# A change to a kernel

A Trainium2 kernel in raw Bass. Each change is traced through the code before it is run; then its result is given, and at the end why.

## The inputs

From the reference program:

~~~python
kernel_name = 'mk_seq_postln_d2_jaxref_r8_4fcd9f'
~~~

The reference program's inputs, by name, type and shape:

~~~text
L0_attn_x: float32 [4, 512, 128]
L0_attn_W_qkv: float32 [384, 128]
L0_attn_W_out: float32 [128, 128]
L0_ffn_shared_w1: float32 [512, 128]
L0_ffn_shared_w2: float32 [128, 512]
L0_ffn_experts_w1: float32 [8, 512, 128]
L0_ffn_experts_w2: float32 [8, 128, 512]
L0_ffn_gate_w: float32 [8, 128]
L1_attn_norm_w: float32 [128]
L1_attn_W_in: float32 [128, 512]
L1_attn_conv_w: float32 [256, 1, 4]
L1_attn_W_x: float32 [256, 96]
L1_attn_W_dt: float32 [64, 256]
L1_attn_b_dt: float32 [256]
L1_attn_A_log: float32 [256, 16]
L1_attn_D_param: float32 [256]
L1_attn_W_out: float32 [256, 128]
L1_ffn_w_router: float32 [128, 8]
L1_ffn_w_gate: float32 [8, 128, 512]
L1_ffn_w_up: float32 [8, 128, 512]
L1_ffn_w_down: float32 [8, 512, 128]
L1_ffn_ws_gate: float32 [128, 512]
L1_ffn_ws_up: float32 [128, 512]
L1_ffn_ws_down: float32 [512, 128]
~~~

## The kernel

This version passes the check below. Parts that the changes do not touch are left out, as marked.

~~~python
import numpy as np
import concourse.bass as bass
from concourse import mybir
from contextlib import ExitStack, contextmanager
F32 = mybir.dt.float32
BF16 = mybir.dt.bfloat16
I32 = mybir.dt.int32
U32 = mybir.dt.uint32
ALU = mybir.AluOpType
ACT = mybir.ActivationFunctionType
AXX = mybir.AxisListType.X
ds = bass.ds
P = 128
D = 128
NB = 4
S = 512
QT = S // P
T = NB * S
NT = T // P
NE = 8
HID = 512
HB = HID // P
ROUTED = (2 * T + NE * (P - 1)) // P
SLOTS = NT + ROUTED
ROWS = ROUTED * P
CLEAR = 3
XW = D + 2
BACK = 4 * T
EI = 256
EH = EI // P
NS = 16
KC = 4
DTR = 64
BC = 2 * NS
LN_EPS = 1e-5
RMS_EPS = 1e-6
SCALE = float(D) ** -0.5
NEVER = -3.0e38
class Steps:
    def __init__(self, eng, sem):
        self.eng, self.sem, self.n, self.marks = eng, sem, 0, 0
    def mark(self, ins):
        ins.then_inc(self.sem, 1)
        self.n = self.n + 1
        self.marks += 1
    def link(self, ins):
        self.mark(ins)
        self.eng.wait_ge(self.sem, self.n)
    @contextmanager
    def loop(self, lo, hi, per):
        base, before = self.n, self.marks
        with self.eng.Fori(0, hi - lo) as i:
            self.n = base + i * per
            yield i + lo
            assert self.marks - before == per, (self.marks - before, per)
        self.n = base + (hi - lo) * per
class Share:
    def __init__(self, sem, base):
        self.sem, self.base = sem, base
    def at(self, n):
        return self.sem, n + self.base
def build(nc, a, out):
    ctx = ExitStack()
    with ctx:
        def sb(name, shape, dt=F32):
            return ctx.enter_context(nc.sbuf_tensor(name, shape, dt))
        def sem(name):
            return ctx.enter_context(nc.semaphore(name))
        xs = [nc.dram_tensor(f"xs{l}", (ROWS, XW), F32).ap() for l in range(2)]
        xn_rows = nc.dram_tensor("xn_rows", (T, D), F32).ap()
        y_shared = nc.dram_tensor("y_shared", (T, D), F32).ap()
        y_choice = nc.dram_tensor("y_choice", (2 * T, D), F32).ap()
        x_all = sb("x_all", [P, NT * XW])
        ident = sb("ident", [P, P])
        ones = sb("ones", [P, P])
        before = sb("before", [P, P])
        wq = sb("wq", [P, D]); wk = sb("wk", [P, D]); wv = sb("wv", [P, D]); woT = sb("woT", [P, D])
        wqk = sb("wqk", [P, D]); wvo = sb("wvo", [P, D])
        gate = [sb(f"gate{l}", [P, NE]) for l in range(2)]
        w1 = sb("w1", [P, (NE + 1) * HID])
        w2 = sb("w2", [P, (NE + 1) * HID])
# ... lines 82 to 90 left out
        b_dt = sb("b_dt", [P, EH])
        a_log = sb("a_log", [P, EH * NS])
        a_neg = sb("a_neg", [P, EH * NS])
        d_par = sb("d_par", [P, EH])
        w_out = sb("w_out", [P, EH, D])
        diag = sb("diag", [P, EH * KC, P])
        sel = sb("sel", [3 * BC, BC * P], BF16)
        normed = sb("normed", [P, QT, D])
        normT = sb("normT", [P, S])
        pre = sb("pre", [P, QT, D])
        stats = sb("stats", [P, QT, 6])
        stats_n = sb("stats_n", [P, QT])
        mv = sb("mv", [P, QT, 2])
# ... lines 104 to 132 left out
        def area(at, *shape):
            n = int(np.prod(shape))
            v = work[:, at:at + n]
            if len(shape) == 2:
                v = v.rearrange("p (a b) -> p a b", a=shape[0])
            return v
# ... lines 139 to 157 left out
        res = area(9472, S)
        dA = [area(9984 + 1024 * k, EH, S) for k in range(2)]
        st, hc = ([wide[:, (2 * j + k) * EH * S:(2 * j + k + 1) * EH * S].rearrange("p (h t) -> p h t", h=EH)
                   for k in range(2)] for j in range(2))
        def halves_in(w, at):
            return w[:, at:at + EH * S].rearrange("p (h t) -> p h t", h=EH)
        dbu = [halves_in(w1, k * EH * S) for k in range(2)]
        yg = halves_in(w1, 2 * EH * S); one_w = halves_in(w1, 3 * EH * S)
        cc = [w2[:, k * S:(k + 1) * S] for k in range(2)]
        dts = w2[0:DTR, 2 * S:3 * S]
        hc += [halves_in(w2, (4 + k * EH) * S) for k in range(2)]
        d_diag = [wq, wk]
        hi = sb("hi", [3 * BC, S], BF16); mid = sb("mid", [3 * BC, S], BF16)
        parts = sb("parts", [3 * BC, S], BF16)
        ps = ctx.enter_context(nc.psum_tensor("ps", [P, 8, 512], F32))
        def bank(k, n=512):
            return ps[:, k, 0:n]
        def tile_of(ap, t):
            return ap[:, ds(t * D, D)]
        def x_tile(t):
            return x_all[:, ds(t * XW, D)]
        def x_seq(b):
            return x_all[:, ds(b * QT * XW, QT * XW)].rearrange("p (q w) -> p q w", w=XW)[:, :, 0:D]
        def tiles(ap):
            return ap.rearrange("p (q d) -> p q d", d=D)
        def layers(name, per_layer):
            s = sem(name)
            return [Share(s, l * per_layer) for l in range(2)]
        def fills(k):
            return (SLOTS - k + 3) // 4
        ld_x = sem("ld_x"); ld_gate = sem("ld_gate"); ld_att = sem("ld_att"); ld_f0 = sem("ld_f0"); ld_f1 = sem("ld_f1"); ld_ss = sem("ld_ss")
        zero_set = sem("zero_set"); xs_zeroed = sem("xs_zeroed")
        consts = sem("consts"); diag_set = sem("diag_set")
# ... lines 191 to 197 left out
        normed_set = layers("normed_set", NB); kept = layers("kept", NB)
        xs_stored = layers("xs_stored", 16 * NB)
# ... lines 200 to 222 left out
        a_set = sem("a_set"); ssq_set = sem("ssq_set"); rms_set = sem("rms_set"); xn_set = sem("xn_set")
        xn_ps = sem("xn_ps"); xnT_set = sem("xnT_set"); xi_ps = sem("xi_ps"); z_ps = sem("z_ps"); xi_set = sem("xi_set")
        conv_ps = sem("conv_ps"); conv_th = sem("conv_th"); z_th = sem("z_th"); xa_set = sem("xa_set")
        zs_set = sem("zs_set"); dtl_ps = sem("dtl_ps"); bc_ps = sem("bc_ps"); dts_set = sem("dts_set"); hi_set = sem("hi_set")
        parts_set = sem("parts_set"); dl_ps = sem("dl_ps"); soft_abs = sem("soft_abs"); soft_exp = sem("soft_exp")
        soft_ln = sem("soft_ln"); soft_fix = sem("soft_fix"); du_set = sem("du_set"); delta_set = sem("delta_set")
        b_ps = sem("b_ps"); c_ps = sem("c_ps"); dA_set = sem("dA_set"); cc_set = sem("cc_set")
        dbu_set = sem("dbu_set"); st_set = sem("st_set"); hc_set = sem("hc_set"); y_sum = sem("y_sum")
        yg_set = sem("yg_set"); o_ps = sem("o_ps"); o_added = sem("o_added")
        block = ctx.enter_context(nc.Block())
        LOOP_LO = NT + 4 + 1
        LOOP_TRIPS = (SLOTS - 2 - LOOP_LO) // 4
        COUNT_STEP, EGAP_STEP = -1, 1
        def slot_steps(loop, step):
            for i in range(-2, LOOP_LO):
                step(0, i)
            with loop as m:
                for k in range(4):
                    step(m, LOOP_LO + k)
            for i in range(LOOP_LO + 4 * LOOP_TRIPS, SLOTS + 1):
                step(0, i)
        before_ps, tiles_ps = (ps[:, 0, P + k * NT * NE:P + (k + 1) * NT * NE] for k in range(2))
        GROUPS = (((0, 1), (1, NB)), ((0, NB // 2), (NB // 2, NB)))
        def valid(i, n=SLOTS):
            return not isinstance(i, int) or 0 <= i < n
        ROUTE_STEPS = 9
        def wait_pos(eng, s, value):
            if isinstance(value, int) and value <= 0:
                return
            eng.wait_ge(*s.at(value))
        @block.sync
        def _(sp):
            def load_seq(b):
                if not isinstance(b, int):
                    sp.wait_ge(xbT_ps, b)
                sp.dma_start(xb, a["x"][ds(b * S, S), :].rearrange("(q p) d -> p q d", p=P)).then_inc(xb_loaded, 16)
            def load_weights(done, *pairs):
                for dst, name in pairs:
                    sp.dma_start(dst[:], a[name]).then_inc(done, 16)
            load_seq(0)
            load_weights(ld_att, (wq, "wq"), (wk, "wk"), (wv, "wv"), (woT, "woT"))
            load_weights(ld_gate, (gate[0], "gate0"), (gate[1], "gate1"))
            sp.dma_start(x_all[:].rearrange("p (t w) -> p t w", w=XW)[:, :, 0:D],
                         a["x"].rearrange("(t p) d -> p t d", p=P)).then_inc(ld_x, 16)
            with sp.Fori(1, NB) as b:
                load_seq(b)
            load_weights(ld_ss, (norm_w, "norm_w"), (w_in, "w_in"), (conv, "conv"), (w_dtl, "w_dtl"), (w_bc3, "w_bc3"),
                         (w_dt, "w_dt"), (b_dt, "b_dt"), (a_log, "a_log"), (d_par, "d_par"), (w_out, "w_out"))
            def moe(l):
                def keep_rows(b):
                    sp.wait_ge(*normed_set[l].at(b + 1))
                    sp.dma_start(xn_rows[ds(b * S, S), :].rearrange("(q p) d -> p q d", p=P),
                                 normed[:, :, :]).then_inc(xs_stored[l].sem, 16)
                def load(i, k, rows, w):
                    if not isinstance(i, int) or i >= 4:
                        sp.wait_ge(*xT_set[l].at(i - 3))
                    sp.dma_start(xin[k % 4][:, 0:w], rows).then_inc(xin_loaded[l][k % 4].sem, 16)
                def load_own(i, k):
                    load(i, k, xn_rows[ds(i * P, P), :], D)
                def load_routed(i, k):
                    load(i, k, xs[l][ds((i - NT) * P, P), :], XW)
                with sp.Fori(0, NB - 1) as b:
                    keep_rows(b)
                sp.wait_ge(*xs_stored[l].at(16 * (NB - 1)))
                for i in range(4):
                    load_own(i, i)
                keep_rows(NB - 1)
                sp.wait_ge(*xs_stored[l].at(16 * NB))
                with sp.Fori(0, (NT - 4) // 4) as m:
                    for k in range(4):
                        load_own(m * 4 + (k + 4), k)
                sp.wait_ge(*scattered[l].at(16 * 2 * NT))
                trips = ROUTED // 4
                with sp.Fori(0, trips) as m:
                    for k in range(4):
                        load_routed(m * 4 + (NT + k), k)
                for i in range(NT + 4 * trips, SLOTS):
                    load_routed(i, i)
                for k in range(4):
                    sp.wait_ge(*ys_stored[l][k].at(16 * NT // 4))
                    sp.wait_ge(*ys_sent[l][k].at(16 * (fills(k) - NT // 4)))
                for b in range(NB):
                    if b >= 2:
                        sp.wait_ge(*gathered[l][b % 2].at(b // 2 * 48))
                    for dst, src in ((shared, y_shared[b * S:(b + 1) * S, :]), (y_k[0], y_choice[b * S:(b + 1) * S, :]),
                                     (y_k[1], y_choice[T + b * S:T + (b + 1) * S, :])):
                        sp.dma_start(tiles(dst[:, b * S:(b + 1) * S]), src.rearrange("(q p) d -> p q d", p=P))\
                            .then_inc(gathered[l][b % 2].sem, 16)
            moe(0)
            load_weights(ld_f1, (wg, "wg"), (wu, "wu"), (wd, "wd"))
            moe(1)
            with sp.Fori(0, NB) as b:
                sp.wait_ge(*layer_out[1].at(b + 1))
                sp.dma_start(out[ds(b * S, S), :].rearrange("(q p) d -> p q d", p=P),
                             x_seq(b)).then_inc(out_stored, 16)
            sp.wait_ge(out_stored, 16 * NB)
        @block.tensor
        def _(pe):
            mm_ = nc.tensor.matmul
            tr = nc.tensor.transpose
            pe.wait_ge(ld_att, 64)
            mm_(bank(5, P), wq[:, :], wk[:, :], start=True, stop=True).then_inc(w_ps, 1)
            mm_(bank(6, P), wv[:, :], woT[:, :], start=True, stop=True).then_inc(w_ps, 1)
            pe.wait_ge(consts, 4)
            pe.wait_ge(w_set, 2)
            def project(b):
# ... lines 329 to 332 left out
                pe.wait_ge(xbT_set, b + 1)
                mm_(bank(5), wqk[:, :], xbT, start=True, stop=True).then_inc(qm_ps, 1)
                for q in range(QT):
                    last = mm_(ps[:, 6, q * P:(q + 1) * P], xbT[:, q * P:(q + 1) * P], wvo[:, :], start=True, stop=True)
                last.then_inc(v_ps, 1)
            def router(l, b):
                pe.wait_ge(*normed_set[l].at(b + 1))
                for q in range(QT):
                    last = tr(ps[:, 5, q * P:(q + 1) * P], normed[:, q, :], ident[:, :])
# ... lines 342 to 348 left out
            def attend(b, first, final):
                pe.wait_ge(qmT_set, b + 1)
                for q in range(QT):
                    mm_(bank(q), qmT[:, q * P:(q + 1) * P], xbT, start=True, stop=True).then_inc(scores_ps, 1)
                pe.wait_ge(v_set, b + 1)
                if not final:
                    project(b + 1)
                def turn(q):
                    pe.wait_ge(probs_set, b * QT + (q + 1))
                    if q > 0 or not first:
                        pe.wait_ge(pT_set, b * QT + q)
                    for k in range(QT):
                        last = tr(ps[:, 7, k * P:(k + 1) * P], probs[:, q, k * P:(k + 1) * P], ident[:, :])
                    last.then_inc(pT_ps, 1)
                def context(q):
                    pe.wait_ge(pT_set, b * QT + (q + 1))
                    if q == 0 and not first:
                        pe.wait_ge(ctx_added, b)
                    for k in range(QT):
                        last = mm_(ps[:, 4, q * P:(q + 1) * P], pT[q % 2][:, k * P:(k + 1) * P],
                                   tile_of(v_all, b * QT + k), start=(k == 0), stop=(k == QT - 1))
                    last.then_inc(ctx_ps, 1)
# ... lines 371 to 388 left out
                def counts():
                    pe.wait_ge(*mask_set[l].at(1))
                    pe.wait_ge(*xT_set[l].at(COUNT_STEP + 2))
                    flat = mask[:, :, :].rearrange("p t e -> p (t e)")
                    mm_(before_ps, before[:, :], flat, start=True, stop=True)
                    mm_(tiles_ps, ones[:, :], flat, start=True, stop=True).then_inc(count_ps[l].sem, 1)
                    pe.wait_ge(*counts_taken[l].at(1))
# ... lines 396 to 447 left out
            pe.wait_ge(diag_set, EH * KC + EH)
            pe.wait_ge(consts, 5)
            pe.wait_ge(a_set, 2)
            def turn_xn(x):
                pe.wait_ge(xn_set, x + 1)
                for q in range(QT):
                    last = tr(ps[:, 5, q * P:(q + 1) * P], xn[:, q, :], ident[:, :])
                last.then_inc(xn_ps, 1)
            def project_x(x):
                pe.wait_ge(xnT_set, x + 1)
                for h in range(EH):
                    mm_(bank(5 - h), w_in[:, h * P:(h + 1) * P], xnT, start=True, stop=True).then_inc(xi_ps, 1)
            def convolve(x, h, taps):
                if taps[0] == 0:
                    pe.wait_ge(xi_set, x * EH + (h + 1))
                for k in taps:
                    last = mm_(bank(5 - h), diag[:, h * KC + k, :], xi[:, h, k:k + S], start=(k == 0), stop=(k == KC - 1))
                if taps[-1] == KC - 1:
                    last.then_inc(conv_ps, 1)
            def project_dt_low(x):
                pe.wait_ge(xa_set, x * EH + EH)
                for h in range(EH):
                    last = mm_(ps[0:DTR, 5, :], w_dtl[:, h, :], xa[:, h, :], start=(h == 0), stop=(h == EH - 1))
                last.then_inc(dtl_ps, 1)
            def project_dt(x):
                pe.wait_ge(dts_set, x + 1)
                for h in range(EH):
                    last = mm_(bank(4 + h), w_dt[:, h * P:(h + 1) * P], dts, start=True, stop=True)
                last.then_inc(dl_ps, 1)
            def project_bc(x):
                for h in range(EH):
                    last = mm_(ps[0:3 * BC, 3, :], w_bc3[:, h, :], xa[:, h, :], start=(h == 0), stop=(h == EH - 1))
                last.then_inc(bc_ps, 1)
            def project_z(b):
                pe.wait_ge(soft_abs, b + 1)
                for h in range(EH):
                    mm_(bank(3 + h), w_in[:, EI + h * P:EI + (h + 1) * P], xnT, start=True, stop=True).then_inc(z_ps, 1)
            def project_out(b):
                for q in range(QT):
                    for h in range(EH):
                        last = mm_(ps[:, 3, q * P:(q + 1) * P], yg[:, h, q * P:(q + 1) * P], w_out[:, h, :],
                                   start=(h == 0), stop=(h == EH - 1))
                last.then_inc(o_ps, 1)
            def turn_normed(b):
                pe.wait_ge(*normed_set[1].at(b + 1))
                for q in range(QT):
                    last = tr(ps[:, 3, q * P:(q + 1) * P], normed[:, q, :], ident[:, :])
                last.then_inc(nT_ps[1].sem, 1)
            def route_out(b):
                pe.wait_ge(*nT_set[1].at(b + 1))
                for q in range(QT):
                    last = mm_(ps[:, 3, q * NE:(q + 1) * NE], normT[:, q * P:(q + 1) * P], gate[1][:, :],
                               start=True, stop=True)
                last.then_inc(logit_ps[1].sem, 1)
            def spread_b(n, j):
                if not isinstance(n, int) or n >= 2:
                    pe.wait_ge(dbu_set, n - 1)
                mm_(bank(j % 2), sel[:, j * P:(j + 1) * P], parts[:, :], start=True, stop=True).then_inc(b_ps, 1)
            def spread_c(n, j):
                if not isinstance(n, int) or n >= 1:
                    pe.wait_ge(cc_set, n)
                mm_(bank(2), sel[:, (j + NS) * P:(j + NS + 1) * P], parts[:, :], start=True, stop=True).then_inc(c_ps, 1)
            def add_up(n, j):
                pe.wait_ge(hc_set, n + 1)
                for h in range(EH):
                    last = mm_(bank(6 + h), ident[:, :], hc[j % 4][:, h, :], start=False, stop=(j == NS - 1))
                last.then_inc(y_sum, 1)
            def states(b, after, before):
                pe.wait_ge(parts_set, b + 1)
                spread_b(b * NS, 0)
                if after:
                    add_up(b * NS - 2, NS - 2)
                for j in range(NS):
                    if j < NS - 1:
                        spread_b(b * NS + (j + 1), j + 1)
                    spread_c(b * NS + j, j)
                    if j == 0:
                        project_z(b)
                        if after:
                            add_up(b * NS - 1, NS - 1)
                    if j == 1 and before:
                        turn_xn(b + 1)
                    if j == 2:
                        if after:
                            pe.wait_ge(yg_set, b)
                        for h in range(EH):
                            mm_(bank(6 + h), d_diag[h][:, :], xa[:, h, :], start=True, stop=False)
                    if j == 3:
                        pe.wait_ge(zs_set, b * EH + EH)
                        if before:
                            project_x(b + 1)
                        if after:
                            project_out(b - 1)
                    if after:
                        if j == 8:
                            turn_normed(b - 1)
                        if j == 9:
                            route_out(b - 1)
                    if before:
                        if j in (4, 5):
                            convolve(b + 1, 0, ((0, 1), (2, 3))[j - 4])
                        if j in (6, 7):
                            convolve(b + 1, 1, ((0, 1), (2, 3))[j - 6])
                        if j == 9:
                            project_dt_low(b + 1)
                        if j == 10:
                            project_dt(b + 1)
                        if j == 11:
                            if after:
                                pe.wait_ge(*logits_set[1].at(b))
                            project_bc(b + 1)
                    if j >= 2:
                        add_up(b * NS + (j - 2), j - 2)
# ... lines 561 to 579 left out
        def _(act):
            A = nc.scalar.activation
            steps = Steps(act, act_step)
            def cp(dst, src, **kw):
                return A(dst, src, ACT.Copy, **kw)
            act.wait_ge(w_ps, 1)
# ... lines 586 to 588 left out
            def project(b):
                act.wait_ge(xbT_ps, b + 1)
                cp(xbT, bank(6)).then_inc(xbT_set, 1)
            def values(b):
                act.wait_ge(v_ps, b + 1)
                cp(v_all[:, ds(b * S, S)], bank(6)).then_inc(v_set, 1)
            def router(l, b, k=5):
                act.wait_ge(*nT_ps[l].at(b + 1))
                cp(normT[:, :], bank(k)).then_inc(nT_set[l].sem, 1)
            def attend(b, first, final):
                def soften(q):
                    act.wait_ge(nmax_set, b * QT + (q + 1))
                    A(probs[:, q, :], bank(q), ACT.Exp, bias=nmx[:, q:q + 1], scale=SCALE,
                      accum_out=rs[:, q:q + 1]).then_inc(probs_set, 1)
# ... lines 603 to 623 left out
            def moe(l):
                def exp_gaps():
                    act.wait_ge(*gap_set[l].at(1))
                    A(egap[:, :], gap[:, :], ACT.Exp).then_inc(egap_set[l].sem, 1)
                    if l:
                        act.wait_ge(*gap_set[l].at(2))
                        A(sc[:, :, :], l2[:, :, :], ACT.Exp).then_inc(egap_set[l].sem, 1)
                def step(m, k):
                    i = m * 4 + k
                    h, t, y = i + 1, i, i - 1
                    if isinstance(m, int) and i == EGAP_STEP:
                        exp_gaps()
                    if valid(h):
                        p = (k + 1) % 2
                        act.wait_ge(*h_ps[l].at(h + 1))
                        wait_pos(act, hs_set[l], h - 1)
                        A(th[p], bank(4 + p), ACT.Tanh, scale=0.5).then_inc(th_set[l].sem, 1)
                    if valid(t):
                        p = k % 2
                        act.wait_ge(*hT_ps[l].at(t + 1))
                        wait_pos(act, y_ps[l], t - 1)
                        cp(hT[p], bank(2 + p)).then_inc(hT_set[l].sem, 1)
                    if valid(y):
                        q = (k - 1) % 4
                        act.wait_ge(*y_ps[l].at(y + 1))
                        if isinstance(y, int) and y < NT + 4:
                            wait_pos(act, ys_stored[l][q], y // 4 * 16)
                        else:
                            wait_pos(act, ys_sent[l][q], (m + ((k - 1) // 4 - NT // 4)) * 16)
                        A(yout[q][:, :], bank(1, D), ACT.Copy, scale=0.5).then_inc(yout_set[l].sem, 1)
                        if isinstance(y, int) and y < NT:
                            act.wait_ge(*yout_set[l].at(y + 1))
                            act.dma_start(y_shared[y * P:(y + 1) * P, :], yout[q][:, :]).then_inc(ys_stored[l][q].sem, 16)
                slot_steps(act.Fori(0, LOOP_TRIPS), step)
                if l:
                    for g in range(2):
                        deviate(l, g)
            def deviate(l, g):
                first, end = GROUPS[l][g]
                act.wait_ge(*var_set[l].at(g + 1))
                A(srt[:, first * QT:end * QT], all_mv[:, first * QT:end * QT, 1], ACT.Sqrt).then_inc(std_set[l].sem, 1)
            def squares(b):
                act.wait_ge(*layer_out[0].at(b + 1))
                for q in range(QT):
                    last = A(tile_of(shared, b * QT + q), x_tile(b * QT + q), ACT.Square, scale=D ** -0.5,
                             accum_out=ssq[:, b * QT + q:b * QT + q + 1])
                last.then_inc(ssq_set, 1)
# ... lines 671 to 673 left out
            def scale_rows(x):
                for q in range(QT):
                    last = A(xn[:, q, :], x_tile(x * QT + q), ACT.Copy, scale=rms[:, ds(x * QT + q, 1)])
                last.then_inc(xn_set, 1)
            def take_xnT(x):
                act.wait_ge(xn_ps, x + 1)
                A(xnT, bank(5), ACT.Copy, scale=norm_w[:, 0:1]).then_inc(xnT_set, 1)
            def take_xi(x):
                for h in range(EH):
                    act.wait_ge(xi_ps, x * EH + (h + 1))
                    cp(xi[:, h, KC - 1:KC - 1 + S], bank(5 - h)).then_inc(xi_set, 1)
            def tanh_conv(x, h):
                act.wait_ge(conv_ps, x * EH + (h + 1))
                A(u1[:, h, :], bank(5 - h), ACT.Tanh).then_inc(conv_th, 1)
            def take_dt_low(x):
                act.wait_ge(dtl_ps, x + 1)
                cp(dts, ps[0:DTR, 5, :]).then_inc(dts_set, 1)
            def soft_parts(x):
                act.wait_ge(dl_ps, x + 1)
# ... lines 693 to 696 left out
                    last = A(u3[:, h, :], bank(4 + h), ACT.Relu, bias=b_dt[:, h:h + 1])
                last.then_inc(soft_abs, 1)
                act.wait_ge(act_step, steps.n)
                A(u2, u1, ACT.Exp, scale=-1.0).then_inc(soft_exp, 1)
            def take_hi(x):
                act.wait_ge(bc_ps, x + 1)
                cp(hi[:, :], ps[0:3 * BC, 3, :]).then_inc(hi_set, 1)
            def soft_log(x):
                act.wait_ge(soft_exp, x + 1)
                A(u1, u2, ACT.Ln, bias=1.0).then_inc(soft_ln, 1)
            def tanh_z(b):
                for h in range(EH):
                    act.wait_ge(z_ps, b * EH + (h + 1))
                    A(u2[:, h, :], bank(3 + h), ACT.Tanh, scale=0.5).then_inc(z_th, 1)
            def keep(b):
                act.wait_ge(*normed_set[1].at(b + 1))
                cp(x_seq(b), normed[:, :, :]).then_inc(kept[1].sem, 1)
            def decay(n, j):
                if not isinstance(n, int) or n >= 2:
                    act.wait_ge(st_set, n - 1)
                for h in range(EH):
                    lo = 1 if h else 0
                    last = A(dA[j % 2][:, h, lo:S], delta[:, h, lo:S], ACT.Exp, scale=a_neg[:, j + h * NS:j + h * NS + 1])
                last.then_inc(dA_set, 1)
            def take_c(n, j):
                act.wait_ge(c_ps, n + 1)
                if not isinstance(n, int) or n >= 2:
                    act.wait_ge(hc_set, n - 1)
                cp(cc[j % 2], bank(2)).then_inc(cc_set, 1)
            def states(b, after, before):
                act.wait_ge(delta_set, b + 1)
                decay(b * NS, 0)
                for j in range(NS):
                    if j < NS - 1:
                        decay(b * NS + (j + 1), j + 1)
                    take_c(b * NS + j, j)
                    if j == 0 and before:
                        scale_rows(b + 1)
                    if j == 1:
                        tanh_z(b)
                    if after:
                        if j == 7:
                            keep(b - 1)
                        if j == 8:
                            router(1, b - 1, 3)
                    if before:
                        if j == 1:
                            take_xnT(b + 1)
                        if j == 3:
                            take_xi(b + 1)
                        if j == 5:
                            tanh_conv(b + 1, 0)
                        if j == 7:
                            tanh_conv(b + 1, 1)
                        if j == 9:
                            take_dt_low(b + 1)
                        if j == 10:
                            soft_parts(b + 1)
                        if j == 12:
                            take_hi(b + 1)
                        if j == 12:
                            soft_log(b + 1)
# ... lines 759 to 782 left out
        def _(dve):
            V = nc.vector
            steps = Steps(dve, dve_step)
            link = steps.link
            def take_qm(b):
                dve.wait_ge(qm_ps, b + 1)
                V.tensor_copy(qmT, bank(5)).then_inc(qmT_set, 1)
            def take_logits(l, b, k=6):
                dve.wait_ge(*logit_ps[l].at(b + 1))
                V.tensor_copy(logits[:].rearrange("p t e -> p (t e)")[:, ds(b * QT * NE, QT * NE)],
                              ps[:, k, 0:QT * NE]).then_inc(logits_set[l].sem, 1)
            def norm_stats(done):
                for q in range(QT):
                    steps.mark(V.bn_stats(stats[:, q, :], pre[:, q, :]))
                dve.wait_ge(dve_step, steps.n)
                V.tensor_copy(stats_n[:, :], stats[:, :, 0])
                for q in range(QT - 1):
                    V.bn_aggr(mv[:, q, :], stats[:, q, :])
                done(V.bn_aggr(mv[:, QT - 1, :], stats[:, QT - 1, :]))
            NORM_STEPS = QT
            def norm_apply(l, b):
                dve.wait_ge(*rstd_set[l].at(b + 1))
                for q in range(QT):
                    last = V.tensor_scalar(normed[:, q, :], pre[:, q, :], mv[:, q, 0:1], rstd[:, q:q + 1],
                                           ALU.subtract, ALU.mult)
                last.then_inc(normed_set[l].sem, 1)
            def reuse(l, b):
                dve.wait_ge(*xs_stored[l].at(b * 16 + 16))
                dve.wait_ge(*kept[l].at(b + 1))
# ... lines 812 to 821 left out
            ATT_NORM = NORM_STEPS
# ... lines 823 to 854 left out
                def over_e(ap):
                    return ap.unsqueeze(2).to_broadcast(tok_exp)
                def over_t(ap):
                    return ap.unsqueeze(1).to_broadcast(tok_exp)
# ... lines 859 to 985 left out
            def variances(l, g):
                first, end = GROUPS[l][g]
                dve.wait_ge(dve_step, steps.n)
                v = all_mv[:, first * QT:end * QT, 1]
                V.tensor_scalar(v, v, LN_EPS, None, ALU.add).then_inc(var_set[l].sem, 1)
            def norm_group(l, g):
                first, end = GROUPS[l][g]
                dve.wait_ge(*std_set[l].at(g + 1))
                link(V.reciprocal(inv[:, first * QT:end * QT], srt[:, first * QT:end * QT]))
                for b in range(first, end):
                    for t in range(b * QT, b * QT + QT):
                        last = V.tensor_scalar(x_tile(t), tile_of(shared, t), all_mv[:, t, 0:1], inv[:, t:t + 1],
                                               ALU.subtract, ALU.mult)
                    last.then_inc(layer_out[l].sem, 1)
# ... lines 1000 to 1007 left out
            def activate(x, h):
                dve.wait_ge(conv_th, x * EH + (h + 1))
                V.scalar_tensor_tensor(out=xa[:, h, :], in0=u1[:, h, :], scalar=1.0, in1=bank(5 - h),
                                       op0=ALU.add, op1=ALU.mult).then_inc(xa_set, 1)
            def one_plus(x):
                dve.wait_ge(soft_exp, x + 1)
                V.tensor_scalar(one_w, u2, 1.0, -1.0, ALU.add, ALU.add).then_inc(fix_mid, 1)
            def split_bc(x):
                dve.wait_ge(hi_set, x + 1)
                link(V.tensor_tensor(res[0:3 * BC, :], ps[0:3 * BC, 3, :], hi[:, :], ALU.subtract))
                link(V.tensor_copy(mid[:, :], res[0:3 * BC, :]))
            def soft_sum(x):
                dve.wait_ge(soft_ln, x + 1)
                link(V.tensor_tensor(u3, u3, u1, ALU.add))
            def hand_over(x):
                if not isinstance(x, int) or x > 0:
                    dve.wait_ge(c_ps, x * NS)
                V.tensor_copy(parts[0:BC, :], hi[0:BC, :])
                V.tensor_copy(parts[BC:2 * BC, :], mid[BC:2 * BC, :])
                V.tensor_tensor(parts[2 * BC:3 * BC, :], res[2 * BC:3 * BC, :], mid[2 * BC:3 * BC, :],
                                ALU.subtract).then_inc(parts_set, 1)
                dve.wait_ge(soft_fix, x + 1)
                if not isinstance(x, int) or x > 0:
                    dve.wait_ge(dA_set, x * NS)
                V.tensor_tensor(delta, u3, u2, ALU.add).then_inc(delta_set, 1)
            def weigh_input(x):
                dve.wait_ge(delta_set, x + 1)
                link(V.tensor_tensor(du, delta, xa, ALU.mult))
            def activate_z(b):
                if not isinstance(b, int) or b > 0:
                    dve.wait_ge(yg_set, b)
                for h in range(EH):
                    dve.wait_ge(z_th, b * EH + (h + 1))
                    V.scalar_tensor_tensor(out=zs[:, h, :], in0=u2[:, h, :], scalar=1.0, in1=bank(3 + h),
                                           op0=ALU.add, op1=ALU.mult).then_inc(zs_set, 1)
            def gate_sum(b):
                dve.wait_ge(y_sum, b * NS + NS)
                dve.wait_ge(zs_set, b * EH + EH)
                V.scalar_tensor_tensor(out=yg, in0=ps[:, 6:8, :], scalar=0.5, in1=zs,
                                       op0=ALU.mult, op1=ALU.mult).then_inc(yg_set, 1)
            def add_residual(b):
                dve.wait_ge(o_ps, b + 1)
                V.scalar_tensor_tensor(out=pre[:, :, :], in0=x_seq(b), scalar=2.0,
                                       in1=tiles(bank(3)), op0=ALU.mult, op1=ALU.add).then_inc(o_added, 1)
                dve.wait_ge(o_added, b + 1)
                norm_stats(lambda ins: ins.then_inc(stats_set[1].sem, 1))
            def state(n, j, between):
                dve.wait_ge(b_ps, n + 1)
                if not isinstance(n, int) or n >= 2:
                    dve.wait_ge(st_set, n - 1)
                V.tensor_tensor(dbu[j % 2], du, bank(j % 2).unsqueeze(1).to_broadcast([P, EH, S]), ALU.mult)\
                    .then_inc(dbu_set, 1)
                between()
                dve.wait_ge(dbu_set, n + 1)
                dve.wait_ge(dA_set, n + 1)
                if not isinstance(n, int) or n >= 2:
                    dve.wait_ge(hc_set, n - 1)
                V.tensor_tensor_scan(st[j % 2].rearrange("p h t -> p (h t)"),
                                     dA[j % 2].rearrange("p h t -> p (h t)"),
                                     dbu[j % 2].rearrange("p h t -> p (h t)"), 0.0,
                                     ALU.mult, ALU.add).then_inc(st_set, 1)
            def states(b, after, before):
                for j in range(NS):
                    def between():
                        if after:
                            if j == 1:
                                gate_sum(b - 1)
                            if j == 4:
                                add_residual(b - 1)
                            if j == 6:
                                if not isinstance(b, int) or b > 1:
                                    reuse(1, b - 2)
                                norm_apply(1, b - 1)
                            if j == 10:
                                take_logits(1, b - 1, 3)
                        if j == 2:
                            activate_z(b)
                        if before:
                            if j in (7, 9):
                                activate(b + 1, (j - 7) // 2)
                            if j == 12:
                                one_plus(b + 1)
                            if j == 13:
                                split_bc(b + 1)
                            if j == 14:
                                soft_sum(b + 1)
                            if j == 15:
                                hand_over(b + 1)
                    state(b * NS + j, j, between)
                if before:
                    weigh_input(b + 1)
# ... lines 1099 to 1124 left out
        def _(pool):
            G = nc.gpsimd
# ... lines 1127 to 1129 left out
            G.affine_select(out=ident[:, :], in_=ident[:, :], compare_op=ALU.not_equal, fill=1.0, base=0,
                            pattern=[[-1, P]], channel_multiplier=1).then_inc(consts, 1)
            G.memset(ones[:, :], 1.0).then_inc(consts, 1)
            pool.wait_ge(consts, 2)
            G.affine_select(out=before[:, :], in_=ones[:, :], compare_op=ALU.is_gt, fill=0.0, base=0,
                            pattern=[[1, P]], channel_multiplier=-1).then_inc(consts, 1)
            link(G.memset(half[:, :], -0.5))
            link(G.memset(eps[:, 0, :], LN_EPS))
            G.memset(eps[:, 1, :], RMS_EPS).then_inc(consts, 1)
            G.memset(zero, 0.0).then_inc(zero_set, 1)
            sel3 = sel[:].rearrange("r (j m) -> r j m", m=P)
            link(G.memset(sel[:], 0.0))
            for g in range(2):
                link(G.affine_select(out=sel3, in_=sel3, compare_op=ALU.not_equal, fill=1.0,
                                     base=-g * BC, pattern=[[-1, BC], [0, P]], channel_multiplier=1))
            G.affine_select(out=sel3, in_=sel3, compare_op=ALU.not_equal, fill=1.0,
                            base=-2 * BC, pattern=[[-1, BC], [0, P]], channel_multiplier=1).then_inc(consts, 1)
            G.iota(rank8i[:, :], pattern=[[-1, NE]], base=NE, channel_multiplier=0).then_inc(consts, 1)
            G.iota(tokeni[:, :], pattern=[[P, NT]], base=0, channel_multiplier=1).then_inc(consts, 1)
            G.iota(slot_rowi[:, :], pattern=[[P, ROUTED]], base=0, channel_multiplier=0).then_inc(consts, 1)
            def diagonals():
                pool.wait_ge(ld_ss, 160)
                link(G.tensor_scalar(conv[:, :, :], conv[:, :, :], 0.5, None, ALU.mult))
                for h in range(EH):
                    for k in range(KC):
                        G.tensor_scalar(diag[:, h * KC + k, :], ident[:, :], conv[:, h, k:k + 1], None, ALU.mult)\
                            .then_inc(diag_set, 1)
                    G.tensor_scalar(d_diag[h][:, :], ident[:, :], d_par[:, h:h + 1], None, ALU.mult)\
                        .then_inc(diag_set, 1)
            def inverse_std(l, b):
                pool.wait_ge(*stats_set[l].at(b + 1))
                link(G.tensor_tensor(mv[:, :, 1], mv[:, :, 1], eps[:, 0, 0:QT], ALU.add))
                G.tensor_tensor(rstd[:, :], mv[:, :, 1], half[:, 0:QT], ALU.pow).then_inc(rstd_set[l].sem, 1)
            def clear_rows(l, lo, hi):
                pool.dma_start(xs[l].rearrange("(p c) w -> p (c w)", p=P)[:, lo * XW:hi * XW],
                               zero[:, lo * XW:hi * XW]).then_inc(xs_zeroed, 16)
            def norm_attention():
                def one(b):
                    inverse_std(0, b)
                    pool.wait_ge(*normed_set[0].at(b + 1))
                    G.tensor_copy(x_seq(b), normed[:, :, :]).then_inc(kept[0].sem, 1)
                one(0)
                pool.wait_ge(zero_set, 1)
                clear_rows(0, 0, ROUTED)
                with steps.loop(1, NB, 1) as b:
                    one(b)
            def inverse_rms(g):
                first, end = GROUPS[0][g]
                own = slice(first * QT, end * QT)
                pool.wait_ge(ssq_set, end)
                G.tensor_tensor(ssq[:, own], ssq[:, own], eps[:, 1, own], ALU.add).then_inc(rms_mid, 1)
                pool.wait_ge(rms_mid, g + 1)
                G.tensor_tensor(rms[:, own], ssq[:, own], half[:, own], ALU.pow).then_inc(rms_set, 1)
            def lost_part(x):
                pool.wait_ge(soft_exp, x + 1)
                pool.wait_ge(fix_mid, x + 1)
                pool.wait_ge(soft_ln, x + 1)
                G.tensor_tensor(u2, u2, one_w, ALU.subtract).then_inc(soft_fix, 1)
            def states(b, after, before):
                for j in range(NS):
                    n = b * NS + j
                    pool.wait_ge(st_set, n + 1)
                    pool.wait_ge(cc_set, n + 1)
                    if not isinstance(n, int) or n >= 4:
                        pool.wait_ge(y_sum, n - 3)
                    G.tensor_tensor(hc[j % 4], st[j % 2],
                                    cc[j % 2].unsqueeze(1).to_broadcast([P, EH, S]), ALU.mult).then_inc(hc_set, 1)
                    if j == 4 and after:
                        inverse_std(1, b - 1)
                    if j == 13 and before:
                        lost_part(b + 1)
            def state_space():
                inverse_rms(0)
# ... lines 1203 to 1209 left out
            def moe(l):
                pool.wait_ge(*rows_set[l].at(1))
                pool.wait_ge(*kept[l].at(NB))
                pool.wait_ge(xs_zeroed, 16 * (1 + l * ROUTED // CLEAR))
                for t in range(NT):
                    for k in range(2):
                        G.indirect_dma_start(out=xs[l], out_offset=bass.IndirectOffsetOnAxis(ap=rows[k][:, t:t + 1], axis=0),
                                             in_=x_all[:, t * XW:(t + 1) * XW], in_offset=None).then_inc(scattered[l].sem, 16)
                if l == 0:
                    diagonals()
                for y in range(NT, SLOTS):
                    if l == 0 and (y - NT) % CLEAR == 0:
                        clear_rows(1, y - NT, y - NT + CLEAR)
                    pool.wait_ge(*yout_set[l].at(y + 1))
                    G.indirect_dma_start(out=y_choice, out_offset=bass.IndirectOffsetOnAxis(ap=dest[:, y:y + 1], axis=0),
                                         in_=yout[y % 4][:, :], in_offset=None, bounds_check=2 * T - 1,
                                         oob_is_err=False).then_inc(ys_sent[l][y % 4].sem, 16)
# ... lines 1227 to 1230 left out
def kernel(**inputs):
# ... lines 1232 to 1262 left out
    args = {k: nc.dram_tensor(f"in_{k}", v.shape, mybir.dt.from_np(v.dtype), kind="ExternalInput").ap()
            for k, v in put.items()}
    out = nc.dram_tensor("out", (T, D), F32, kind="ExternalOutput").ap()
# ... lines 1266 to 1269 left out
~~~

## The check

Each version is built for the chip and then run in the instruction-level simulator with its race detector on. The run must end, and the outputs must be finite and agree with the reference within bounds. A version can fail by a data race, a semaphore race, a deadlock, NaN or inf, wrong values, a read of memory that it has not written, or a refusal by the build. The simulator fills memory that was never written with NaN and refuses most reads of bytes that still belong to an earlier tile.

## Change 1, to the kernel above

~~~diff
--- before.py
+++ after.py
@@ -70,6 +70,7 @@
         xn_rows = nc.dram_tensor("xn_rows", (T, D), F32).ap()
         y_shared = nc.dram_tensor("y_shared", (T, D), F32).ap()
         y_choice = nc.dram_tensor("y_choice", (2 * T, D), F32).ap()
+        c_rows = nc.dram_tensor("c_rows", (NB * NS, S), F32).ap()
         x_all = sb("x_all", [P, NT * XW])
         ident = sb("ident", [P, P])
         ones = sb("ones", [P, P])
@@ -94,7 +95,8 @@
         d_par = sb("d_par", [P, EH])
         w_out = sb("w_out", [P, EH, D])
         diag = sb("diag", [P, EH * KC, P])
-        sel = sb("sel", [3 * BC, BC * P], BF16)
+        sel = sb("sel", [3 * BC, NS * P], BF16)
+        crow = sb("crow", [BC, S])
         normed = sb("normed", [P, QT, D])
         normT = sb("normT", [P, S])
         pre = sb("pre", [P, QT, D])
@@ -161,10 +163,9 @@
                    for k in range(2)] for j in range(2))
         def halves_in(w, at):
             return w[:, at:at + EH * S].rearrange("p (h t) -> p h t", h=EH)
-        dbu = [halves_in(w1, k * EH * S) for k in range(2)]
         yg = halves_in(w1, 2 * EH * S); one_w = halves_in(w1, 3 * EH * S)
-        cc = [w2[:, k * S:(k + 1) * S] for k in range(2)]
-        dts = w2[0:DTR, 2 * S:3 * S]
+        cc = [w2[:, k * S:(k + 1) * S] for k in range(4)]
+        dts = w1[0:DTR, 0:S]
         hc += [halves_in(w2, (4 + k * EH) * S) for k in range(2)]
         d_diag = [wq, wk]
         hi = sb("hi", [3 * BC, S], BF16); mid = sb("mid", [3 * BC, S], BF16)
@@ -172,6 +173,7 @@
         ps = ctx.enter_context(nc.psum_tensor("ps", [P, 8, 512], F32))
         def bank(k, n=512):
             return ps[:, k, 0:n]
+        dbu = ps[:, 1:3, :]
         def tile_of(ap, t):
             return ap[:, ds(t * D, D)]
         def x_tile(t):
@@ -226,7 +228,8 @@
         zs_set = sem("zs_set"); dtl_ps = sem("dtl_ps"); bc_ps = sem("bc_ps"); dts_set = sem("dts_set"); hi_set = sem("hi_set")
         parts_set = sem("parts_set"); dl_ps = sem("dl_ps"); soft_abs = sem("soft_abs"); soft_exp = sem("soft_exp")
         soft_ln = sem("soft_ln"); soft_fix = sem("soft_fix"); du_set = sem("du_set"); delta_set = sem("delta_set")
-        b_ps = sem("b_ps"); c_ps = sem("c_ps"); dA_set = sem("dA_set"); cc_set = sem("cc_set")
+        b_ps = sem("b_ps"); dA_set = sem("dA_set"); crow_set = sem("crow_set"); c_stored = sem("c_stored")
+        cc_loaded = [sem(f"cc_loaded{k}") for k in range(4)]
         dbu_set = sem("dbu_set"); st_set = sem("st_set"); hc_set = sem("hc_set"); y_sum = sem("y_sum")
         yg_set = sem("yg_set"); o_ps = sem("o_ps"); o_added = sem("o_added")
         block = ctx.enter_context(nc.Block())
@@ -310,6 +313,17 @@
                             .then_inc(gathered[l][b % 2].sem, 16)
             moe(0)
             load_weights(ld_f1, (wg, "wg"), (wu, "wu"), (wd, "wd"))
+            def spread_c(b):
+                sp.wait_ge(crow_set, b + 1)
+                sp.dma_start(c_rows[b * NS:(b + 1) * NS, :], crow[NS:BC, :]).then_inc(c_stored, 16)
+                sp.wait_ge(c_stored, b * 16 + 16)
+                for j in range(NS):
+                    n = b * NS + j
+                    if n >= 4:
+                        sp.wait_ge(hc_set, n - 3)
+                    sp.dma_start(cc[j % 4], c_rows[n:n + 1, :].to_broadcast([P, S])).then_inc(cc_loaded[j % 4], 16)
+            for b in range(NB):
+                spread_c(b)
             moe(1)
             with sp.Fori(0, NB) as b:
                 sp.wait_ge(*layer_out[1].at(b + 1))
@@ -500,13 +514,9 @@
                                start=True, stop=True)
                 last.then_inc(logit_ps[1].sem, 1)
             def spread_b(n, j):
-                if not isinstance(n, int) or n >= 2:
-                    pe.wait_ge(dbu_set, n - 1)
-                mm_(bank(j % 2), sel[:, j * P:(j + 1) * P], parts[:, :], start=True, stop=True).then_inc(b_ps, 1)
-            def spread_c(n, j):
                 if not isinstance(n, int) or n >= 1:
-                    pe.wait_ge(cc_set, n)
-                mm_(bank(2), sel[:, (j + NS) * P:(j + NS + 1) * P], parts[:, :], start=True, stop=True).then_inc(c_ps, 1)
+                    pe.wait_ge(dbu_set, n)
+                mm_(bank(0), sel[:, j * P:(j + 1) * P], parts[:, :], start=True, stop=True).then_inc(b_ps, 1)
             def add_up(n, j):
                 pe.wait_ge(hc_set, n + 1)
                 for h in range(EH):
@@ -520,7 +530,6 @@
                 for j in range(NS):
                     if j < NS - 1:
                         spread_b(b * NS + (j + 1), j + 1)
-                    spread_c(b * NS + j, j)
                     if j == 0:
                         project_z(b)
                         if after:
@@ -700,6 +709,9 @@
                 A(u2, u1, ACT.Exp, scale=-1.0).then_inc(soft_exp, 1)
             def take_hi(x):
                 act.wait_ge(bc_ps, x + 1)
+                if not isinstance(x, int) or x > 0:
+                    act.wait_ge(c_stored, x * 16)
+                cp(crow[:, :], ps[0:BC, 3, :]).then_inc(crow_set, 1)
                 cp(hi[:, :], ps[0:3 * BC, 3, :]).then_inc(hi_set, 1)
             def soft_log(x):
                 act.wait_ge(soft_exp, x + 1)
@@ -718,18 +730,12 @@
                     lo = 1 if h else 0
                     last = A(dA[j % 2][:, h, lo:S], delta[:, h, lo:S], ACT.Exp, scale=a_neg[:, j + h * NS:j + h * NS + 1])
                 last.then_inc(dA_set, 1)
-            def take_c(n, j):
-                act.wait_ge(c_ps, n + 1)
-                if not isinstance(n, int) or n >= 2:
-                    act.wait_ge(hc_set, n - 1)
-                cp(cc[j % 2], bank(2)).then_inc(cc_set, 1)
             def states(b, after, before):
                 act.wait_ge(delta_set, b + 1)
                 decay(b * NS, 0)
                 for j in range(NS):
                     if j < NS - 1:
                         decay(b * NS + (j + 1), j + 1)
-                    take_c(b * NS + j, j)
                     if j == 0 and before:
                         scale_rows(b + 1)
                     if j == 1:
@@ -1021,7 +1027,7 @@
                 link(V.tensor_tensor(u3, u3, u1, ALU.add))
             def hand_over(x):
                 if not isinstance(x, int) or x > 0:
-                    dve.wait_ge(c_ps, x * NS)
+                    dve.wait_ge(b_ps, x * NS)
                 V.tensor_copy(parts[0:BC, :], hi[0:BC, :])
                 V.tensor_copy(parts[BC:2 * BC, :], mid[BC:2 * BC, :])
                 V.tensor_tensor(parts[2 * BC:3 * BC, :], res[2 * BC:3 * BC, :], mid[2 * BC:3 * BC, :],
@@ -1053,9 +1059,9 @@
                 norm_stats(lambda ins: ins.then_inc(stats_set[1].sem, 1))
             def state(n, j, between):
                 dve.wait_ge(b_ps, n + 1)
-                if not isinstance(n, int) or n >= 2:
-                    dve.wait_ge(st_set, n - 1)
-                V.tensor_tensor(dbu[j % 2], du, bank(j % 2).unsqueeze(1).to_broadcast([P, EH, S]), ALU.mult)\
+                if not isinstance(n, int) or n >= 1:
+                    dve.wait_ge(st_set, n)
+                V.tensor_tensor(dbu, du, bank(0).unsqueeze(1).to_broadcast([P, EH, S]), ALU.mult)\
                     .then_inc(dbu_set, 1)
                 between()
                 dve.wait_ge(dbu_set, n + 1)
@@ -1064,7 +1070,7 @@
                     dve.wait_ge(hc_set, n - 1)
                 V.tensor_tensor_scan(st[j % 2].rearrange("p h t -> p (h t)"),
                                      dA[j % 2].rearrange("p h t -> p (h t)"),
-                                     dbu[j % 2].rearrange("p h t -> p (h t)"), 0.0,
+                                     dbu.rearrange("p h t -> p (h t)"), 0.0,
                                      ALU.mult, ALU.add).then_inc(st_set, 1)
             def states(b, after, before):
                 for j in range(NS):
@@ -1141,9 +1147,9 @@
             link(G.memset(sel[:], 0.0))
             for g in range(2):
                 link(G.affine_select(out=sel3, in_=sel3, compare_op=ALU.not_equal, fill=1.0,
-                                     base=-g * BC, pattern=[[-1, BC], [0, P]], channel_multiplier=1))
+                                     base=-g * BC, pattern=[[-1, NS], [0, P]], channel_multiplier=1))
             G.affine_select(out=sel3, in_=sel3, compare_op=ALU.not_equal, fill=1.0,
-                            base=-2 * BC, pattern=[[-1, BC], [0, P]], channel_multiplier=1).then_inc(consts, 1)
+                            base=-2 * BC, pattern=[[-1, NS], [0, P]], channel_multiplier=1).then_inc(consts, 1)
             G.iota(rank8i[:, :], pattern=[[-1, NE]], base=NE, channel_multiplier=0).then_inc(consts, 1)
             G.iota(tokeni[:, :], pattern=[[P, NT]], base=0, channel_multiplier=1).then_inc(consts, 1)
             G.iota(slot_rowi[:, :], pattern=[[P, ROUTED]], base=0, channel_multiplier=0).then_inc(consts, 1)
@@ -1189,11 +1195,11 @@
                 for j in range(NS):
                     n = b * NS + j
                     pool.wait_ge(st_set, n + 1)
-                    pool.wait_ge(cc_set, n + 1)
+                    pool.wait_ge(cc_loaded[j % 4], b * (16 * NS // 4) + 16 * (j // 4 + 1))
                     if not isinstance(n, int) or n >= 4:
                         pool.wait_ge(y_sum, n - 3)
                     G.tensor_tensor(hc[j % 4], st[j % 2],
-                                    cc[j % 2].unsqueeze(1).to_broadcast([P, EH, S]), ALU.mult).then_inc(hc_set, 1)
+                                    cc[j % 4].unsqueeze(1).to_broadcast([P, EH, S]), ALU.mult).then_inc(hc_set, 1)
                     if j == 4 and after:
                         inverse_std(1, b - 1)
                     if j == 13 and before:
~~~

### Trace

1. The hunks, in order.
 - DRAM gains `c_rows` (64 x 512 fp32).
 - `sel` shrinks from 32 to 16 blocks of 128 columns, and `crow` [32, 512] fp32 is new.
 - `dbu` leaves `w1` for PSUM banks 1 and 2, as one buffer. `cc` becomes four buffers at `w2` columns 0 to 2047. `dts` moves to `w1[0:64, 0:512]`.
 - `c_ps` and `cc_set` go. `crow_set`, `c_stored` and `cc_loaded[0..3]` come.
 - SP gains `spread_c(b)` for b = 0..3 between the `ld_f1` loads and `moe(1)`.
 - PE: `spread_b` uses bank 0 only and waits `dbu_set, n`; its `spread_c` is gone.
 - ACT: `take_hi` also writes `crow`; `take_c` is gone.
 - DVE: `hand_over` waits `b_ps, x * NS`; `state` waits `st_set, n` and writes PSUM `dbu`, which the scan reads.
 - Pool: `affine_select` patterns use NS; `states` waits `cc_loaded` and reads `cc[j % 4]`.

2. Space and layout. Per partition `sel` falls from 8192 to 4096 bytes and `crow` adds 2048, so use falls. `w2` has 9 * 512 = 4608 columns: `cc` takes 0..2047, `hc[2]` 2048..3071, `hc[3]` 3072..4095. In `w1`, `dts` takes 0..511, `yg` begins at 2048 and `one_w` at 3072. Nothing overlaps.

3. Is the smaller `sel` right? It is zero except where r - 32g - j = 0 for g = 0, 1, 2, with j in 0..15. Those are the B rows of the three parts. C rows 16..31 are no longer selected, and only `spread_c` on PE used them. The selector stays correct.

4. Do the C values have the right source? `take_hi` waits `bc_ps, x + 1`, copies `ps[0:BC, 3, :]` to `crow` and increments `crow_set`. SP stores `crow[16:32]` to rows 16b..16b+15, waits `c_stored` at 16b+16, then broadcasts row n. The write lands before the read, because the full count is waited for. Overwriting `crow` for x = 1 waits `c_stored` 16, which says the x = 0 store is complete. Values and order hold.

5. Can two loads of one `cc` slot be in flight together? Load n = 4 waits `hc_set` 1; Pool reached that after `cc_loaded[0]` 16. Load 16 waits `hc_set` 13, and slot 0 was last read by multiply 12. Pool at b = 1, j = 0 waits 64 + 16 = 80, the fifth load of slot 0. At n = 63 slot 3 waits 192 + 64 = 256, sixteen loads of 16. The counts agree, one DMA per semaphore at a time.

6. PSUM `dbu` legality. `tensor_tensor` takes `du` from SBUF and bank 0 from PSUM and writes fp32 to banks 1 and 2. The scan takes `dA` from SBUF and `dbu` from PSUM. The Trainium skill's PSUM page allows at most one PSUM tensor input per VectorE instruction and 4-byte writes, so both are within it. `ps[:, 1:3, :]` is contiguous, so the flattening is sound.

7. Does anything else touch banks 0 to 2 during a state step? PE writes bank 0 for n+1 only after `dbu_set` n+1, so the DVE read of bank 0 has ended. The printed projections use banks 3 to 5, and sums use 6 and 7. DVE rewrites `dbu` for n after `st_set` n, so scan n-1 is complete. Leaving the region, PE's last `add_up` waits `hc_set` 64, behind `st_set` 64. No collision appears.

8. `hand_over(x)` rewrites `parts` after `b_ps` 16x. Matmul 16x-1 is the last reader of the old `parts`, now that C matmuls are gone. This closes.

9. SP is one in-order stream, so what did it do in this interval before the edit? It went straight into `moe(1)`, whose `with sp.Fori(0, NB - 1) as b: keep_rows(b)` waits `normed_set[1]` and stores `normed` with `.then_inc(xs_stored[l].sem, 16)`. Now `for b in range(NB): spread_c(b)` stands in front. Does anyone need those stores before `spread_c(3)` has finished?

10. DVE does. In `states`, at j = 6 with `after`, it runs `reuse(1, b - 2)` when b is a register or above 1. That is `dve.wait_ge(*xs_stored[l].at(b * 16 + 16))`. The base for layer 1 is 16 * NB = 64.
 - b = 1: if emitted by a register loop, the argument is -1 and the wait is for 64, which layer 0 supplied. It passes.
 - b = 2: the argument is 0 and the wait is for 80. That needs layer 1's `keep_rows(0)`.

 The budget of 64 per layer equals the four `keep_rows` stores, so no other contribution to the count fits.

11. Can SP reach `keep_rows(0)` while DVE is held at b = 2, j = 6, n = 38? DVE has issued `dbu` 38 (`dbu_set` 39) and scans 0..37 (`st_set` 38). `between()` comes before scan 38, so that scan is not issued.
 - Pool for n = 38 waits `st_set` 39, so `hc_set` stops at 38.
 - SP in `spread_c(2)` loads n = 41 on `hc_set` 38, and for n = 42 waits `hc_set` 39. It stops there.
 - ACT: `decay(40)` waits `st_set` 39 and stops.
 - PE: `spread_b(40)`, issued in iteration j = 7, waits `dbu_set` 40 and stops, before `project_bc(3)` at j = 11.

 SP needs Pool's 39th product, Pool needs DVE's scan 38, and DVE needs a store that SP issues only after all four `spread_c` calls. The cycle is closed. Even without SP's stop at n = 42, `spread_c(3)` needs `crow_set` 4, which comes from ACT's `take_hi(3)` at j = 12 of b = 2, beyond the same stop.

12. Could the first two batches hang earlier? For b = 0, `crow_set` 1 comes from the preparation in ACT's left-out lines; `take_hi(1)` runs at j = 12 of b = 0, and `take_hi(2)` at j = 12 of b = 1. Neither depends on `xs_stored[1]` above 64. Progress to n = 38 is consistent with the printed lines.

13. Weighing. The layout, the selector, the C values, the load counts and the PSUM move all close. The stalled cycle of SP, Pool and DVE depends on no timing and arises on every schedule in the third sequence of the state-space pass. The expected first failure is a deadlock.

Verdict before the run: it deadlocks (chance of passing: 3 in 100).

### Result

The version deadlocked.

~~~text
DeadlockException: Deadlock detected!
simulate(): machine quiescent with 25 timeline(s) still parked — deadlock:
  Core 0: DVE waits for SP, SP waits for PL, PL waits for DVE.
  The program has branches, so an instruction said to be still to come may never run.
  Core 0: DVE is stuck at I-5613 (EventSemaphore, just before kernel.py:812): xs_stored (Sem133) is 64 and must be >= 80. SP I-402 (DMACopy, kernel.py:277) would add 16, but comes 28 instructions after I-342, where SP is stuck; 1 more instruction would add to it.
  Core 0: SP is stuck at I-342 (DMACopy, kernel.py:324): hc_set (Sem210) is 38 and must be >= 39. PL I-6867 (TensorTensor, kernel.py:1201) adds 1 on each pass of its l
~~~

## Trying a fix

Steps 9 to 11 found this fault. DVE's line gives `xs_stored` 64 against 80, the wait of `reuse(1, 0)`; SP's gives `hc_set` 38 against 39, before load n = 42. The message is cut in SP's line. Layer 1's early `keep_rows` calls must come between the `spread_c` calls.

~~~diff
--- before.py
+++ after.py
@@ -285,6 +285,12 @@
                 def load_routed(i, k):
                     load(i, k, xs[l][ds((i - NT) * P, P), :], XW)
-                with sp.Fori(0, NB - 1) as b:
-                    keep_rows(b)
+                if l:
+                    spread_c(0)
+                    for b in range(1, NB):
+                        spread_c(b)
+                        keep_rows(b - 1)
+                else:
+                    with sp.Fori(0, NB - 1) as b:
+                        keep_rows(b)
                 sp.wait_ge(*xs_stored[l].at(16 * (NB - 1)))
                 for i in range(4):
@@ -323,6 +329,4 @@
                         sp.wait_ge(hc_set, n - 3)
                     sp.dma_start(cc[j % 4], c_rows[n:n + 1, :].to_broadcast([P, S])).then_inc(cc_loaded[j % 4], 16)
-            for b in range(NB):
-                spread_c(b)
             moe(1)
             with sp.Fori(0, NB) as b:
~~~

`keep_rows(b - 1)` follows `spread_c(b)`, whose last load needs `hc_set` 16b + 12. `normed_set[1]` b comes at j = 6 of sequence b, and DVE needs the store only at j = 6 of sequence b + 1, so the cycle opens. Layer 1 still issues four stores, keeping its budget of 64. The remaining risk is a later fault hidden so far, such as an overlap in the left-out views or in the final steps; passing is likely. Chance of passing: 82 in 100.

The patched version passed the check.

The run confirms that the cycle is gone and no second fault shows in the simulator; the patched version was not run on a chip. It cures the fault, giving up an earlier issue of each of layer 1's first three stores. "must come between" is too strict: `keep_rows(2)` follows `spread_c(3)`, and `keep_rows(b - 1)` could also stand inside `spread_c(b)`, before its load at j = 10. For b = 3, "sequence b + 1" does not exist; DVE's final steps are left out.

## Why change 1 failed

The rule comes from the code: SP executes its waits in stream order, and a wait whose count is still short passes only if the missing increments are in flight or can still be issued. In the original kernel SP entered `moe(1)` directly after the `ld_f1` loads, so nothing that depended on DVE's later scans stood before its stores. A chip, not run, would hang too, since the code's semaphore cycle depends on no timing.

The trace in hindsight. The forecast of a deadlock was right, and steps 9 to 11 decided it. Step 10 inferred from the budget of 64 that no contribution besides the four `keep_rows` stores fits; the message names I-402 and one more instruction, both still ahead of SP. Step 12 leaned on ACT's left-out lines for the first `crow_set`, and the stop at n = 38 settles that the earlier batches ran. The patched version supports the layout, selector and PSUM findings in the simulator only.

To carry over. When a blocking loop is added to an engine's stream ahead of existing work, list each semaphore which that later work increments and check whether an engine feeding the new loop waits on one of them before the loop can end.
